# Start-up reordered around chunk 0, all first loads moved to the sync queue, and the high-part split of x moved from GpSimd to ScalarE

A Trainium2 kernel in raw Bass, reviewed for correctness before it was run.

## The reference

~~~python
import numpy as np
import jax
import jax.numpy as jnp
def _softmax(x, axis=-1):
    return jax.nn.softmax(x, axis=axis)
def _gelu(x):
    return jax.nn.gelu(x, approximate=True)
def _silu(x):
    return jax.nn.silu(x)
def _sigmoid(x):
    return jax.nn.sigmoid(x)
def _layernorm(x, axis=-1, eps=1e-05):
    m = jnp.mean(x, axis=axis, keepdims=True)
    v = jnp.var(x, axis=axis, keepdims=True)
    return (x - m) / jnp.sqrt(v + eps)
def _scatter_add(tgt, idx, src, axis=0):
    return tgt.at[idx].add(src)
def _segment_sum(src, seg, n):
    return jax.ops.segment_sum(src, seg, n)
kernel_name = 'mk_cond_resid_d1_seqx_r2_7f8ea8'
def setup_inputs(seed: int=0):
    np.random.seed(seed)
    _w = jnp.asarray
    def _rec_inputs():
        import jax
        import jax.numpy as jnp
        _rk = jax.random.key(seed)
        x = -5.722e-05 + 0.9998 * jax.random.normal(jax.random.fold_in(_rk, 1), (2, 2048, 512), jnp.float32)
        _lenS = 2048 - jax.random.randint(jax.random.fold_in(_rk, 7), (2,), 0, max(1, 2048 // 4) + 1, jnp.int32)
        _lenS2 = 2048 - jax.random.randint(jax.random.fold_in(_rk, 8), (2,), 0, max(1, 2048 // 4) + 1, jnp.int32)
        cond_1024 = -0.0142567 + 1.00875 * jax.random.normal(jax.random.fold_in(_rk, 11), (2, 512), jnp.float32)
        return (x, cond_1024)
    x, cond_1024 = _rec_inputs()
    def _L0_cond_setup():
        import jax, jax.numpy as jnp
        import numpy as np
        MODEL_DIM = 512
        NUM_HEADS = 16
        HEAD_DIM = MODEL_DIM // NUM_HEADS
        BATCH = 16
        KEY_LEN = 2048
        key = jax.random.key(seed)
        ks = jax.random.split(key, 10)
        u = lambda k, shape: jax.random.uniform(k, shape, jnp.float32, -0.5, 0.5)
        return {'hidden_states': jax.random.normal(ks[0], (BATCH, 1, MODEL_DIM), jnp.float32), 'key_value_states': jax.random.normal(ks[1], (BATCH, KEY_LEN, MODEL_DIM), jnp.float32), 'Wq': u(ks[2], (MODEL_DIM, MODEL_DIM)), 'bq': u(ks[3], (MODEL_DIM,)), 'Wk': u(ks[4], (MODEL_DIM, MODEL_DIM)), 'bk': u(ks[5], (MODEL_DIM,)), 'Wv': u(ks[6], (MODEL_DIM, MODEL_DIM)), 'bv': u(ks[7], (MODEL_DIM,)), 'Wo': u(ks[8], (MODEL_DIM, MODEL_DIM)), 'bo': u(ks[9], (MODEL_DIM,))}
    _L0_cond_all = _L0_cond_setup()
    _L0_cond_in = {k: v for k, v in _L0_cond_all.items() if k in ('Wq', 'bq', 'Wk', 'bk', 'Wv', 'bv', 'Wo', 'bo')}
    del _L0_cond_all
    return {'x': x, 'cond_1024': cond_1024, 'L0_cond_Wq': _L0_cond_in['Wq'], 'L0_cond_bq': _L0_cond_in['bq'], 'L0_cond_Wk': _L0_cond_in['Wk'], 'L0_cond_bk': _L0_cond_in['bk'], 'L0_cond_Wv': _L0_cond_in['Wv'], 'L0_cond_bv': _L0_cond_in['bv'], 'L0_cond_Wo': _L0_cond_in['Wo'], 'L0_cond_bo': _L0_cond_in['bo']}
def reference(x, cond_1024, L0_cond_Wq, L0_cond_bq, L0_cond_Wk, L0_cond_bk, L0_cond_Wv, L0_cond_bv, L0_cond_Wo, L0_cond_bo):
    import jax
    import jax.numpy as jnp
    def _L0_cond_ref(hidden_states, key_value_states, Wq, bq, Wk, bk, Wv, bv, Wo, bo):
        import jax, jax.numpy as jnp
        import numpy as np
        MODEL_DIM = 512
        NUM_HEADS = 16
        HEAD_DIM = MODEL_DIM // NUM_HEADS
        BATCH = 16
        KEY_LEN = 2048
        B, K = (key_value_states.shape[0], key_value_states.shape[1])
        H, Dh = (NUM_HEADS, HEAD_DIM)
        q = hidden_states @ Wq.T + bq
        k = key_value_states @ Wk.T + bk
        v = key_value_states @ Wv.T + bv
        q = q.reshape(B, 1, H, Dh).transpose(0, 2, 1, 3)
        k = k.reshape(B, K, H, Dh).transpose(0, 2, 1, 3)
        v = v.reshape(B, K, H, Dh).transpose(0, 2, 1, 3)
        q = q / jnp.sqrt(jnp.asarray(Dh, q.dtype))
        scores = jnp.einsum('bhqd,bhkd->bhqk', q, k)[:, :, 0, :]
        attn = jnp.clip(scores, 0.0, 1.0)
        context = attn[..., None] * v
        context = context.transpose(0, 2, 1, 3).reshape(B, K, H * Dh)
        output = context @ Wo.T + bo
        return output
    x = x + _L0_cond_ref(cond_1024[:, None, :], x, L0_cond_Wq, L0_cond_bq, L0_cond_Wk, L0_cond_bk, L0_cond_Wv, L0_cond_bv, L0_cond_Wo, L0_cond_bo)
    return x
_drawn_inputs = setup_inputs
def setup_inputs(seed=0):
    import zlib
    import numpy as np
    out = dict(_drawn_inputs(seed))
    spreads = {}
    factors = {'L0_cond_bo': 5.945}
    for name, (base, spread) in spreads.items():
        noise = np.random.default_rng([zlib.crc32(name.encode()), seed]).standard_normal(out[name].shape)
        drawn = base * np.exp(spread * noise) if base else spread * noise
        out[name] = jnp.asarray(drawn.astype(out[name].dtype))
    for name, factor in factors.items():
        out[name] = (out[name] * factor).astype(out[name].dtype)
    return out
~~~

## The kernel before

This version passed the check below.

~~~python
from contextlib import ExitStack
import numpy as np
import concourse.bass as bass
from concourse import mybir
P = 128
BATCH = 2
LEN = 2048
D = 512
HEADS = 16
HEAD_DIM = D // HEADS
KT = D // P
MT = D // P
NT = D // P
ROWS = 512
PER_BATCH = LEN // ROWS
CHUNKS = BATCH * PER_BATCH
REP = P // HEADS
CHUNK = KT * ROWS
SCALE = float(HEAD_DIM) ** -0.5
ROW_HI, ROW_LO, ROW_SMALL = 0, HEADS, 2 * HEADS
C_SELECT = 0
C_SAME = C_SELECT + P
C_HEAD = C_SAME + P
C_LO = C_HEAD + HEADS
C_ALL = C_LO + 1
F32 = mybir.dt.float32
F32R = mybir.dt.float32r
ALU = mybir.AluOpType
ACT = mybir.ActivationFunctionType
def build(nc, x_t, wv_t, wo_t, wq_t, wk_t, cond_t, columns, constants, out_t):
    with ExitStack() as ctx:
        def sb(name, shape, dtype=F32):
            return ctx.enter_context(nc.sbuf_tensor(name, shape, dtype))
        def sem(name):
            return ctx.enter_context(nc.semaphore(name))
        x_all = sb("x_all", [P, CHUNKS * CHUNK])
        def staged(chunk):
            return x_all[:, chunk * CHUNK:(chunk + 1) * CHUNK].rearrange("p (t n) -> p t n", t=KT)
        wv_raw, wo_raw, wk_raw, wq_raw = (staged(c) for c in (4, 5, 6, 7))
        x_hi = sb("x_hi", [P, BATCH, KT, ROWS], F32R)
        x_lo = sb("x_lo", [P, BATCH, KT, ROWS], F32R)
        wv_hi = sb("wv_hi", [P, KT, D], F32R)
        wv_lo = sb("wv_lo", [P, KT, D], F32R)
        wo_hi = sb("wo_hi", [P, MT, D], F32R)
        wo_lo = sb("wo_lo", [P, MT, D], F32R)
        a_for_hi = sb("a_for_hi", [P, BATCH, KT, P], F32R)
        a_for_lo = sb("a_for_lo", [P, BATCH, KT, P], F32R)
        select = sb("select", [P, P], F32R)
        score_hi = sb("score_hi", [P, ROWS], F32R)
        score_parts = sb("score_parts", [P, ROWS], F32R)
        relu = sb("relu", [P, ROWS])
        attn = sb("attn", [P, ROWS])
        context = sb("context", [P, MT, ROWS])
        ctx_hi = sb("ctx_hi", [P, BATCH, MT, ROWS], F32R)
        ctx_lo = sb("ctx_lo", [P, BATCH, MT, ROWS], F32R)
        cond = sb("cond", [P, KT, BATCH])
        cols = sb("cols", [P, 4, MT])
        const = sb("const", [P, C_ALL])
        q_sum = sb("q_sum", [P, MT, BATCH])
        q_heads = sb("q_heads", [P, MT, BATCH, HEADS])
        bk_q = sb("bk_q", [P, MT, BATCH])
        c_score = sb("c_score", [P, BATCH])
        bq, bk, bv, bo = (cols[:, n, :] for n in range(4))
        def bank(name):
            return ctx.enter_context(nc.psum_tensor(name, [P, 512], F32))
        v_bank = [bank(f"v_bank{m}") for m in range(MT)]
        o_bank = [bank(f"o_bank{n}") for n in range(2)]
        s_bank = bank("s_bank")
        b_bank = bank("b_bank")
        q_psum = o_bank[0][:, 0:MT * BATCH].rearrange("p (m b) -> p m b", m=MT)
        c_psum = o_bank[0][:, 64:64 + BATCH]
        a_psum = o_bank[1][:, 0:KT * BATCH * HEADS].rearrange("p (k b h) -> p k b h", k=KT, b=BATCH)
        wv_loaded = [sem(f"wv_loaded{k}") for k in range(KT)]
        x0_loaded = [sem(f"x0_loaded{k}") for k in range(KT)]
        small_loaded = sem("small_loaded")
        wq_loaded = sem("wq_loaded")
        wk_loaded = sem("wk_loaded")
        wo_loaded = sem("wo_loaded")
        x_loaded = sem("x_loaded")
        stored = sem("stored")
        wv_hi_ready, wv_lo_ready = sem("wv_hi_ready"), sem("wv_lo_ready")
        wo_hi_ready, wo_lo_ready = sem("wo_hi_ready"), sem("wo_lo_ready")
        q_done, q_sum_ready, q_ready = sem("q_done"), sem("q_sum_ready"), sem("q_ready")
        a_done, c_done = sem("a_done"), sem("c_done")
        zeros_ready, a_hi_ready, a_ready = sem("zeros_ready"), sem("a_hi_ready"), sem("a_ready")
        c_ready, select_ready = sem("c_ready"), sem("select_ready")
        x_hi_ready, x_lo_ready = sem("x_hi_ready"), sem("x_lo_ready")
        score_done, score_hi_ready, score_parts_ready = sem("score_done"), sem("score_hi_ready"), sem("score_parts_ready")
        spread_done, relu_ready, attn_ready = sem("spread_done"), sem("relu_ready"), sem("attn_ready")
        v_done, context_ready = sem("v_done"), sem("context_ready")
        ctx_hi_ready, ctx_lo_ready = sem("ctx_hi_ready"), sem("ctx_lo_ready")
        o_done, out_ready = sem("o_done"), sem("out_ready")
        def wait(eng, semaphore, count):
            if not isinstance(count, int) or count > 0:
                eng.wait_ge(semaphore, count)
        def x_chunk(c, first=0, tiles=KT):
            return x_all[:, bass.ds(c * CHUNK + first * ROWS, tiles * ROWS)]
        block = ctx.enter_context(nc.Block())
        @block.sync
        def _(sp):
            for k in range(KT):
                sp.dma_start(x_chunk(0, k, 1), x_t[0, :, k * ROWS:(k + 1) * ROWS]).then_inc(x0_loaded[k], 16)
            sp.dma_start(wq_raw, wq_t).then_inc(wq_loaded, 16)
            sp.dma_start(wk_raw, wk_t).then_inc(wk_loaded, 16)
            sp.dma_start(x_chunk(1), x_t[1]).then_inc(x_loaded, 16)
            sp.wait_ge(wv_lo_ready, KT)
            sp.wait_ge(wo_lo_ready, MT)
            sp.wait_ge(a_done, 1)
            with sp.Fori(2, CHUNKS) as c:
                sp.wait_ge(x_loaded, 16 * c - 16)
                sp.dma_start(x_chunk(c), x_t[bass.ds(c, 1)].rearrange("a p n -> (a p) n")).then_inc(x_loaded, 16)
            with sp.Fori(0, CHUNKS - 1) as c:
                sp.wait_ge(out_ready, NT * c + NT)
                sp.dma_start(out_t[bass.ds(c, 1)].rearrange("a p n -> (a p) n"), x_chunk(c)).then_inc(stored, 16)
            for n in range(NT):
                sp.wait_ge(out_ready, NT * (CHUNKS - 1) + n + 1)
                sp.dma_start(out_t[CHUNKS - 1, :, n * ROWS:(n + 1) * ROWS], x_chunk(CHUNKS - 1, n, 1)).then_inc(stored, 16)
            sp.wait_ge(stored, 16 * (CHUNKS - 1 + NT))
        @block.tensor
        def _(pe):
            def product(out, w_hi, w_lo, y_hi, y_lo, first, last):
                pe.matmul(out, w_hi, y_hi, start=first, stop=False)
                pe.matmul(out, w_hi, y_lo, start=False, stop=False)
                return pe.matmul(out, w_lo, y_hi, start=False, stop=last)
            def value_tile(b, m, k):
                at = slice(m * P, (m + 1) * P)
                return product(v_bank[m][:, :], wv_hi[:, k, at], wv_lo[:, k, at],
                               x_hi[:, b, k, :], x_lo[:, b, k, :], k == 0, k == KT - 1)
            def scores(c, b):
                wait(pe, x_lo_ready, KT * c + KT)
                wait(pe, score_parts_ready, c)
                for k in range(KT):
                    pe.matmul(s_bank[:, :], a_for_hi[:, b, k, :], x_hi[:, b, k, :], start=k == 0, stop=False)
                    mm = pe.matmul(s_bank[:, :], a_for_lo[:, b, k, :], x_lo[:, b, k, :], start=False, stop=k == KT - 1)
                mm.then_inc(score_done, 1)
            def values(c, b, m):
                wait(pe, context_ready, MT * (c - 1) + m + 1)
                for k in range(KT):
                    mm = value_tile(b, m, k)
                mm.then_inc(v_done, 1)
            def spread(c):
                wait(pe, score_parts_ready, c + 1)
                wait(pe, relu_ready, c)
                pe.matmul(b_bank[:, :], select[:, :], score_parts[:, :], start=True, stop=True).then_inc(spread_done, 1)
            def outputs(c, b):
                wait(pe, ctx_lo_ready, MT * c + MT)
                for n in range(NT):
                    wait(pe, out_ready, NT * c + n - 1)
                    at = slice(n * P, (n + 1) * P)
                    for m in range(MT):
                        mm = product(o_bank[n % 2][:, :], wo_hi[:, m, at], wo_lo[:, m, at],
                                     ctx_hi[:, b, m, :], ctx_lo[:, b, m, :], m == 0, m == MT - 1)
                    mm.then_inc(o_done, 1)
            def step(c, b):
                scores(c, b)
                values(c, b, 0)
                spread(c)
                for m in range(1, MT):
                    values(c, b, m)
                outputs(c - 1, 1 - b)
            for k in range(KT):
                if k == KT - 1:
                    pe.wait_ge(wq_loaded, 16)
                    pe.wait_ge(small_loaded, 48)
                    for m in range(MT):
                        for t in range(KT):
                            mm = pe.matmul(q_psum[:, m, :], wq_raw[:, t, m * P:(m + 1) * P], cond[:, t, :],
                                           start=t == 0, stop=t == KT - 1)
                    mm.then_inc(q_done, 1)
                pe.wait_ge(wv_lo_ready, k + 1)
                pe.wait_ge(x_lo_ready, k + 1)
                for m in range(MT):
                    mm = value_tile(0, m, k)
                    if k == KT - 1:
                        mm.then_inc(v_done, 1)
            pe.wait_ge(wk_loaded, 16)
            pe.wait_ge(q_ready, 2)
            for k in range(KT):
                for m in range(MT):
                    mm = pe.matmul(a_psum[:, k, :, :], wk_raw[:, m, k * P:(k + 1) * P], q_heads[:, m, :, :],
                                   start=m == 0, stop=m == MT - 1)
            mm.then_inc(a_done, 1)
            for m in range(MT):
                mm = pe.matmul(c_psum, const[:, C_SAME:C_SAME + P], bk_q[:, m, :], start=m == 0, stop=m == MT - 1)
            mm.then_inc(c_done, 1)
            pe.wait_ge(a_ready, 2 * BATCH)
            scores(0, 0)
            pe.wait_ge(select_ready, 1)
            spread(0)
            pe.wait_ge(c_ready, 1)
            pe.wait_ge(wo_lo_ready, MT)
            step(1, 1)
            with pe.Fori(0, PER_BATCH - 1) as i:
                for b in range(BATCH):
                    step(2 * i + 2 + b, b)
            outputs(CHUNKS - 1, 1)
        @block.scalar
        def _(act):
            for k in range(KT):
                act.dma_start(wv_raw[:, k, :], wv_t[:, k, :]).then_inc(wv_loaded[k], 16)
            for to, of in ((cond[:, :, :], cond_t), (cols[:, :, :], columns), (const[:, :], constants)):
                act.dma_start(to, of).then_inc(small_loaded, 16)
            act.dma_start(wo_raw, wo_t).then_inc(wo_loaded, 16)
            for k in range(KT):
                act.wait_ge(wv_loaded[k], 16)
                nc.scalar.copy(wv_hi[:, k, :], wv_raw[:, k, :]).then_inc(wv_hi_ready, 1)
            act.wait_ge(wo_loaded, 16)
            for m in range(MT):
                nc.scalar.copy(wo_hi[:, m, :], wo_raw[:, m, :]).then_inc(wo_hi_ready, 1)
            act.wait_ge(c_ready, 1)
            def step(c, b):
                wait(act, score_done, c + 1)
                wait(act, score_parts_ready, c)
                nc.scalar.copy(score_hi[:, :], s_bank[:, :]).then_inc(score_hi_ready, 1)
                wait(act, spread_done, c + 1)
                wait(act, attn_ready, c)
                nc.scalar.activation(relu[:, :], b_bank[:, :], ACT.Relu, bias=c_score[:, b:b + 1]).then_inc(relu_ready, 1)
                for m in range(MT):
                    wait(act, context_ready, MT * c + m + 1)
                    if m == 0:
                        wait(act, o_done, NT * (c - 1))
                    nc.scalar.copy(ctx_hi[:, b, m, :], context[:, m, :]).then_inc(ctx_hi_ready, 1)
            step(0, 0)
            step(1, 1)
            with act.Fori(0, PER_BATCH - 1) as i:
                for b in range(BATCH):
                    step(2 * i + 2 + b, b)
        @block.gpsimd
        def _(pool):
            for k in range(KT):
                pool.wait_ge(x0_loaded[k], 16)
                nc.gpsimd.tensor_copy(x_hi[:, 0, k, :], x_chunk(0, k, 1)).then_inc(x_hi_ready, 1)
            nc.gpsimd.memset(a_for_hi[:, :, :, :].bitcast(F32), 0.0).then_inc(zeros_ready, 1)
            nc.gpsimd.memset(a_for_lo[:, :, :, :].bitcast(F32), 0.0).then_inc(zeros_ready, 1)
            pool.wait_ge(small_loaded, 48)
            nc.gpsimd.tensor_copy(select[:, :], const[:, C_SELECT:C_SELECT + P]).then_inc(select_ready, 1)
            def hi_of_x(c, b):
                pool.wait_ge(x_loaded, 16 * c)
                wait(pool, v_done, MT * (c - 1))
                nc.gpsimd.tensor_copy(x_hi[:, b, :, :], x_chunk(c)).then_inc(x_hi_ready, KT)
            hi_of_x(1, 1)
            with pool.Fori(0, PER_BATCH - 1) as i:
                for b in range(BATCH):
                    hi_of_x(2 * i + 2 + b, b)
        @block.vector
        def _(dve):
            def lo_part(to, of, hi):
                return nc.vector.tensor_tensor(to, of, hi.bitcast(F32), ALU.subtract)
            for k in range(KT):
                dve.wait_ge(wv_hi_ready, k + 1)
                lo_part(wv_lo[:, k, :], wv_raw[:, k, :], wv_hi[:, k, :]).then_inc(wv_lo_ready, 1)
                dve.wait_ge(x_hi_ready, k + 1)
                lo_part(x_lo[:, 0, k, :], x_chunk(0, k, 1), x_hi[:, 0, k, :]).then_inc(x_lo_ready, 1)
            dve.wait_ge(q_done, 1)
            dve.wait_ge(small_loaded, 48)
            nc.vector.tensor_tensor(q_sum[:, :, :], q_psum, bq.unsqueeze(2).to_broadcast([P, MT, BATCH]),
                                    ALU.add).then_inc(q_sum_ready, 1)
            dve.wait_ge(q_sum_ready, 1)
            nc.vector.scalar_tensor_tensor(
                out=q_heads[:, :, :, :].rearrange("p m b h -> p (m b) h"),
                in0=q_sum[:, :, :].rearrange("p m b -> p (m b)").unsqueeze(2).to_broadcast([P, MT * BATCH, HEADS]),
                scalar=SCALE, in1=const[:, C_HEAD:C_HEAD + HEADS].unsqueeze(1).to_broadcast([P, MT * BATCH, HEADS]),
                op0=ALU.mult, op1=ALU.mult).then_inc(q_ready, 1)
            nc.vector.scalar_tensor_tensor(
                out=bk_q[:, :, :], in0=q_sum[:, :, :], scalar=SCALE,
                in1=bk.unsqueeze(2).to_broadcast([P, MT, BATCH]), op0=ALU.mult, op1=ALU.mult).then_inc(q_ready, 1)
            dve.wait_ge(a_done, 1)
            dve.wait_ge(zeros_ready, 2)
            for b in range(BATCH):
                a = a_psum[:, :, b, :]
                hi = a_for_hi[:, b, :, ROW_HI:ROW_HI + HEADS]
                nc.vector.tensor_copy(hi, a).then_inc(a_hi_ready, 1)
                nc.vector.tensor_copy(a_for_hi[:, b, :, ROW_LO:ROW_LO + HEADS], a)
                nc.vector.tensor_copy(a_for_lo[:, b, :, ROW_HI:ROW_HI + HEADS], a)
                nc.vector.tensor_copy(a_for_lo[:, b, :, ROW_LO:ROW_LO + HEADS], a).then_inc(a_ready, 1)
                dve.wait_ge(a_hi_ready, b + 1)
                lo_part(a_for_hi[:, b, :, ROW_SMALL:ROW_SMALL + HEADS], a, hi).then_inc(a_ready, 1)
            dve.wait_ge(c_done, 1)
            nc.vector.tensor_copy(c_score[:, :], c_psum).then_inc(c_ready, 1)
            def split_scores(c):
                wait(dve, score_hi_ready, c + 1)
                wait(dve, spread_done, c)
                nc.vector.scalar_tensor_tensor(
                    out=score_parts[:, :], in0=score_hi[:, :].bitcast(F32), scalar=const[:, C_LO:C_LO + 1],
                    in1=s_bank[:, :], op0=ALU.mult, op1=ALU.add).then_inc(score_parts_ready, 1)
            def lo_of_context(c, b, m):
                wait(dve, ctx_hi_ready, MT * c + m + 1)
                lo_part(ctx_lo[:, b, m, :], context[:, m, :], ctx_hi[:, b, m, :]).then_inc(ctx_lo_ready, 1)
            def contexts(c, b):
                wait(dve, relu_ready, c + 1)
                nc.vector.tensor_scalar(attn[:, :], relu[:, :], 1.0, None, ALU.min).then_inc(attn_ready, 1)
                wait(dve, attn_ready, c + 1)
                for m in range(MT):
                    wait(dve, v_done, MT * c + m + 1)
                    nc.vector.scalar_tensor_tensor(
                        out=context[:, m, :], in0=v_bank[m][:, :], scalar=bv[:, m:m + 1], in1=attn[:, :],
                        op0=ALU.add, op1=ALU.mult).then_inc(context_ready, 1)
                    if m >= 1:
                        lo_of_context(c, b, m - 1)
                lo_of_context(c, b, MT - 1)
            def add_outputs(c):
                for n in range(NT):
                    wait(dve, o_done, NT * c + n + 1)
                    x_tile = x_chunk(c, n, 1)
                    nc.vector.scalar_tensor_tensor(
                        out=x_tile, in0=o_bank[n % 2][:, :], scalar=bo[:, n:n + 1], in1=x_tile,
                        op0=ALU.add, op1=ALU.add).then_inc(out_ready, 1)
            def lo_of_x(c, b):
                wait(dve, x_hi_ready, KT * c + KT)
                lo_part(x_lo[:, b, :, :], x_chunk(c), x_hi[:, b, :, :]).then_inc(x_lo_ready, KT)
            split_scores(0)
            for m in range(MT):
                dve.wait_ge(wo_hi_ready, m + 1)
                lo_part(wo_lo[:, m, :], wo_raw[:, m, :], wo_hi[:, m, :]).then_inc(wo_lo_ready, 1)
            lo_of_x(1, 1)
            contexts(0, 0)
            split_scores(1)
            contexts(1, 1)
            with dve.Fori(0, PER_BATCH - 1) as i:
                for b in range(BATCH):
                    c = 2 * i + 2 + b
                    lo_of_x(c, b)
                    add_outputs(c - 2)
                    split_scores(c)
                    contexts(c, b)
            add_outputs(CHUNKS - 2)
            add_outputs(CHUNKS - 1)
def constant_columns():
    const = np.zeros((P, C_ALL), np.float32)
    p = np.arange(P)
    head = p // REP
    for first in (ROW_HI, ROW_LO, ROW_SMALL):
        const[first:first + HEADS, C_SELECT:C_SELECT + P] = np.arange(HEADS)[:, None] == head[None, :]
    const[:, C_SAME:C_SAME + P] = head[:, None] == head[None, :]
    const[:, C_HEAD:C_HEAD + HEADS] = head[:, None] == np.arange(HEADS)[None, :]
    const[ROW_LO:ROW_LO + HEADS, C_LO] = -1.0
    return const
def by_value_tile(w):
    w = w.reshape(HEADS, MT, REP, *w.shape[1:])
    return np.moveaxis(w, 1, 2).reshape(P, MT, *w.shape[3:])
def kernel(x, cond_1024, L0_cond_Wq, L0_cond_bq, L0_cond_Wk, L0_cond_bk, L0_cond_Wv, L0_cond_bv, L0_cond_Wo,
           L0_cond_bo):
    import concourse.bacc as bacc
    from concourse.bass_utils import run_bass_kernel_spmd
    x, cond, Wq, bq, Wk, bk, Wv, bv, Wo, bo = (
        np.asarray(a) for a in (x, cond_1024, L0_cond_Wq, L0_cond_bq, L0_cond_Wk, L0_cond_bk, L0_cond_Wv,
                                L0_cond_bv, L0_cond_Wo, L0_cond_bo))
    def in_by_out(w):
        w = by_value_tile(w).reshape(P, MT, KT, P)
        return w.transpose(3, 2, 1, 0).reshape(P, KT, D)
    laid = {
        "x_t": x.reshape(BATCH, PER_BATCH, ROWS, KT, P).transpose(1, 0, 4, 3, 2).reshape(CHUNKS, P, CHUNK),
        "wv_t": in_by_out(Wv),
        "wo_t": by_value_tile(Wo.T),
        "wq_t": in_by_out(Wq),
        "wk_t": by_value_tile(Wk),
        "cond_t": cond.reshape(BATCH, KT, P).transpose(2, 1, 0),
        "columns": np.stack([by_value_tile(bq), by_value_tile(bk), by_value_tile(bv), bo.reshape(NT, P).T], axis=1),
        "constants": constant_columns(),
    }
    laid = {name: np.ascontiguousarray(a) for name, a in laid.items()}
    nc = bacc.Bacc("TRN2", target_bir_lowering=False, num_devices=1)
    ins = [nc.dram_tensor(name, a.shape, mybir.dt.from_np(a.dtype), kind="ExternalInput").ap()
           for name, a in laid.items()]
    out = nc.dram_tensor("out_t", (CHUNKS, P, CHUNK), F32, kind="ExternalOutput").ap()
    build(nc, *ins, out)
    r = run_bass_kernel_spmd(nc, [laid], core_ids=[0])
    out = r.results[0]["out_t"].reshape(PER_BATCH, BATCH, P, NT, ROWS)
    return out.transpose(1, 0, 4, 3, 2).reshape(BATCH, LEN, D)
~~~

## The change

The change shortens the start of the kernel. All first loads are issued from one queue in the order the compute needs them, and the first chunk's value products run one K tile at a time between the q, a and c preparations, so that TensorE begins as soon as the first tile of x and Wv has arrived. ScalarE takes over rounding x to its float32r high part, with a separate semaphore for the first chunk's four tiles, and GpSimd keeps only the zero fills and `select`. The split of Wo moves later, to just before the first output product needs it.

~~~diff
--- before.py
+++ after.py
@@ -83,9 +83,11 @@
         q_done, q_sum_ready, q_ready = sem("q_done"), sem("q_sum_ready"), sem("q_ready")
         a_done, c_done = sem("a_done"), sem("c_done")
         zeros_ready, a_hi_ready, a_ready = sem("zeros_ready"), sem("a_hi_ready"), sem("a_ready")
         c_ready, select_ready = sem("c_ready"), sem("select_ready")
-        x_hi_ready, x_lo_ready = sem("x_hi_ready"), sem("x_lo_ready")
+        x0_hi_ready = sem("x0_hi_ready")
+        x_hi_ready = sem("x_hi_ready")
+        x_lo_ready = sem("x_lo_ready")
         score_done, score_hi_ready, score_parts_ready = sem("score_done"), sem("score_hi_ready"), sem("score_parts_ready")
         spread_done, relu_ready, attn_ready = sem("spread_done"), sem("relu_ready"), sem("attn_ready")
         v_done, context_ready = sem("v_done"), sem("context_ready")
         ctx_hi_ready, ctx_lo_ready = sem("ctx_hi_ready"), sem("ctx_lo_ready")
@@ -97,13 +99,21 @@
             return x_all[:, bass.ds(c * CHUNK + first * ROWS, tiles * ROWS)]
         block = ctx.enter_context(nc.Block())
         @block.sync
         def _(sp):
-            for k in range(KT):
+            def x0_and_wv(k):
                 sp.dma_start(x_chunk(0, k, 1), x_t[0, :, k * ROWS:(k + 1) * ROWS]).then_inc(x0_loaded[k], 16)
+                sp.dma_start(wv_raw[:, k, :], wv_t[:, k, :]).then_inc(wv_loaded[k], 16)
+            x0_and_wv(0)
+            for to, of in ((cond[:, :, :], cond_t), (cols[:, :, :], columns), (const[:, :], constants)):
+                sp.dma_start(to, of).then_inc(small_loaded, 16)
             sp.dma_start(wq_raw, wq_t).then_inc(wq_loaded, 16)
+            x0_and_wv(1)
             sp.dma_start(wk_raw, wk_t).then_inc(wk_loaded, 16)
+            x0_and_wv(2)
+            x0_and_wv(3)
             sp.dma_start(x_chunk(1), x_t[1]).then_inc(x_loaded, 16)
+            sp.dma_start(wo_raw, wo_t).then_inc(wo_loaded, 16)
             sp.wait_ge(wv_lo_ready, KT)
             sp.wait_ge(wo_lo_ready, MT)
             sp.wait_ge(a_done, 1)
             with sp.Fori(2, CHUNKS) as c:
@@ -142,8 +152,10 @@
                 wait(pe, score_parts_ready, c + 1)
                 wait(pe, relu_ready, c)
                 pe.matmul(b_bank[:, :], select[:, :], score_parts[:, :], start=True, stop=True).then_inc(spread_done, 1)
             def outputs(c, b):
+                if isinstance(c, int) and c == 0:
+                    pe.wait_ge(wo_lo_ready, MT)
                 wait(pe, ctx_lo_ready, MT * c + MT)
                 for n in range(NT):
                     wait(pe, out_ready, NT * c + n - 1)
                     at = slice(n * P, (n + 1) * P)
@@ -157,23 +169,31 @@
                 spread(c)
                 for m in range(1, MT):
                     values(c, b, m)
                 outputs(c - 1, 1 - b)
-            for k in range(KT):
-                if k == KT - 1:
-                    pe.wait_ge(wq_loaded, 16)
-                    pe.wait_ge(small_loaded, 48)
-                    for m in range(MT):
-                        for t in range(KT):
-                            mm = pe.matmul(q_psum[:, m, :], wq_raw[:, t, m * P:(m + 1) * P], cond[:, t, :],
-                                           start=t == 0, stop=t == KT - 1)
-                    mm.then_inc(q_done, 1)
+            def first_values(k):
+                pe.wait_ge(x0_hi_ready, k + 1)
+                pe.wait_ge(wv_hi_ready, k + 1)
+                at = [slice(m * P, (m + 1) * P) for m in range(MT)]
+                for m in range(MT):
+                    pe.matmul(v_bank[m][:, :], wv_hi[:, k, at[m]], x_hi[:, 0, k, :], start=k == 0, stop=False)
+                pe.wait_ge(x_lo_ready, k + 1)
+                for m in range(MT):
+                    pe.matmul(v_bank[m][:, :], wv_hi[:, k, at[m]], x_lo[:, 0, k, :], start=False, stop=False)
                 pe.wait_ge(wv_lo_ready, k + 1)
-                pe.wait_ge(x_lo_ready, k + 1)
-                for m in range(MT):
-                    mm = value_tile(0, m, k)
+                for m in range(MT):
+                    mm = pe.matmul(v_bank[m][:, :], wv_lo[:, k, at[m]], x_hi[:, 0, k, :], start=False, stop=k == KT - 1)
                     if k == KT - 1:
                         mm.then_inc(v_done, 1)
+            first_values(0)
+            pe.wait_ge(wq_loaded, 16)
+            pe.wait_ge(small_loaded, 48)
+            for m in range(MT):
+                for t in range(KT):
+                    mm = pe.matmul(q_psum[:, m, :], wq_raw[:, t, m * P:(m + 1) * P], cond[:, t, :],
+                                   start=t == 0, stop=t == KT - 1)
+            mm.then_inc(q_done, 1)
+            first_values(1)
             pe.wait_ge(wk_loaded, 16)
             pe.wait_ge(q_ready, 2)
             for k in range(KT):
                 for m in range(MT):
@@ -182,33 +202,31 @@
             mm.then_inc(a_done, 1)
             for m in range(MT):
                 mm = pe.matmul(c_psum, const[:, C_SAME:C_SAME + P], bk_q[:, m, :], start=m == 0, stop=m == MT - 1)
             mm.then_inc(c_done, 1)
+            first_values(2)
             pe.wait_ge(a_ready, 2 * BATCH)
             scores(0, 0)
+            first_values(3)
             pe.wait_ge(select_ready, 1)
             spread(0)
             pe.wait_ge(c_ready, 1)
-            pe.wait_ge(wo_lo_ready, MT)
             step(1, 1)
             with pe.Fori(0, PER_BATCH - 1) as i:
                 for b in range(BATCH):
                     step(2 * i + 2 + b, b)
             outputs(CHUNKS - 1, 1)
         @block.scalar
         def _(act):
             for k in range(KT):
-                act.dma_start(wv_raw[:, k, :], wv_t[:, k, :]).then_inc(wv_loaded[k], 16)
-            for to, of in ((cond[:, :, :], cond_t), (cols[:, :, :], columns), (const[:, :], constants)):
-                act.dma_start(to, of).then_inc(small_loaded, 16)
-            act.dma_start(wo_raw, wo_t).then_inc(wo_loaded, 16)
-            for k in range(KT):
+                act.wait_ge(x0_loaded[k], 16)
+                nc.scalar.copy(x_hi[:, 0, k, :], x_chunk(0, k, 1)).then_inc(x0_hi_ready, 1)
                 act.wait_ge(wv_loaded[k], 16)
                 nc.scalar.copy(wv_hi[:, k, :], wv_raw[:, k, :]).then_inc(wv_hi_ready, 1)
-            act.wait_ge(wo_loaded, 16)
-            for m in range(MT):
-                nc.scalar.copy(wo_hi[:, m, :], wo_raw[:, m, :]).then_inc(wo_hi_ready, 1)
-            act.wait_ge(c_ready, 1)
+            def hi_of_x(c, b):
+                act.wait_ge(x_loaded, 16 * c)
+                wait(act, v_done, MT * (c - 1))
+                nc.scalar.copy(x_hi[:, b, :, :].rearrange("p k n -> p (k n)"), x_chunk(c)).then_inc(x_hi_ready, 1)
             def step(c, b):
                 wait(act, score_done, c + 1)
                 wait(act, score_parts_ready, c)
                 nc.scalar.copy(score_hi[:, :], s_bank[:, :]).then_inc(score_hi_ready, 1)
@@ -219,39 +237,35 @@
                     wait(act, context_ready, MT * c + m + 1)
                     if m == 0:
                         wait(act, o_done, NT * (c - 1))
                     nc.scalar.copy(ctx_hi[:, b, m, :], context[:, m, :]).then_inc(ctx_hi_ready, 1)
+            hi_of_x(1, 1)
+            act.wait_ge(c_ready, 1)
             step(0, 0)
+            act.wait_ge(wo_loaded, 16)
+            for m in range(MT):
+                nc.scalar.copy(wo_hi[:, m, :], wo_raw[:, m, :]).then_inc(wo_hi_ready, 1)
             step(1, 1)
             with act.Fori(0, PER_BATCH - 1) as i:
                 for b in range(BATCH):
+                    hi_of_x(2 * i + 2 + b, b)
                     step(2 * i + 2 + b, b)
         @block.gpsimd
         def _(pool):
-            for k in range(KT):
-                pool.wait_ge(x0_loaded[k], 16)
-                nc.gpsimd.tensor_copy(x_hi[:, 0, k, :], x_chunk(0, k, 1)).then_inc(x_hi_ready, 1)
             nc.gpsimd.memset(a_for_hi[:, :, :, :].bitcast(F32), 0.0).then_inc(zeros_ready, 1)
             nc.gpsimd.memset(a_for_lo[:, :, :, :].bitcast(F32), 0.0).then_inc(zeros_ready, 1)
             pool.wait_ge(small_loaded, 48)
             nc.gpsimd.tensor_copy(select[:, :], const[:, C_SELECT:C_SELECT + P]).then_inc(select_ready, 1)
-            def hi_of_x(c, b):
-                pool.wait_ge(x_loaded, 16 * c)
-                wait(pool, v_done, MT * (c - 1))
-                nc.gpsimd.tensor_copy(x_hi[:, b, :, :], x_chunk(c)).then_inc(x_hi_ready, KT)
-            hi_of_x(1, 1)
-            with pool.Fori(0, PER_BATCH - 1) as i:
-                for b in range(BATCH):
-                    hi_of_x(2 * i + 2 + b, b)
         @block.vector
         def _(dve):
             def lo_part(to, of, hi):
                 return nc.vector.tensor_tensor(to, of, hi.bitcast(F32), ALU.subtract)
-            for k in range(KT):
+            def first_lo(k):
+                dve.wait_ge(x0_hi_ready, k + 1)
+                lo_part(x_lo[:, 0, k, :], x_chunk(0, k, 1), x_hi[:, 0, k, :]).then_inc(x_lo_ready, 1)
                 dve.wait_ge(wv_hi_ready, k + 1)
                 lo_part(wv_lo[:, k, :], wv_raw[:, k, :], wv_hi[:, k, :]).then_inc(wv_lo_ready, 1)
-                dve.wait_ge(x_hi_ready, k + 1)
-                lo_part(x_lo[:, 0, k, :], x_chunk(0, k, 1), x_hi[:, 0, k, :]).then_inc(x_lo_ready, 1)
+            first_lo(0)
             dve.wait_ge(q_done, 1)
             dve.wait_ge(small_loaded, 48)
             nc.vector.tensor_tensor(q_sum[:, :, :], q_psum, bq.unsqueeze(2).to_broadcast([P, MT, BATCH]),
                                     ALU.add).then_inc(q_sum_ready, 1)
@@ -263,8 +277,9 @@
                 op0=ALU.mult, op1=ALU.mult).then_inc(q_ready, 1)
             nc.vector.scalar_tensor_tensor(
                 out=bk_q[:, :, :], in0=q_sum[:, :, :], scalar=SCALE,
                 in1=bk.unsqueeze(2).to_broadcast([P, MT, BATCH]), op0=ALU.mult, op1=ALU.mult).then_inc(q_ready, 1)
+            first_lo(1)
             dve.wait_ge(a_done, 1)
             dve.wait_ge(zeros_ready, 2)
             for b in range(BATCH):
                 a = a_psum[:, :, b, :]
@@ -274,8 +289,10 @@
                 nc.vector.tensor_copy(a_for_lo[:, b, :, ROW_HI:ROW_HI + HEADS], a)
                 nc.vector.tensor_copy(a_for_lo[:, b, :, ROW_LO:ROW_LO + HEADS], a).then_inc(a_ready, 1)
                 dve.wait_ge(a_hi_ready, b + 1)
                 lo_part(a_for_hi[:, b, :, ROW_SMALL:ROW_SMALL + HEADS], a, hi).then_inc(a_ready, 1)
+            first_lo(2)
+            first_lo(3)
             dve.wait_ge(c_done, 1)
             nc.vector.tensor_copy(c_score[:, :], c_psum).then_inc(c_ready, 1)
             def split_scores(c):
                 wait(dve, score_hi_ready, c + 1)
@@ -305,17 +322,17 @@
                     nc.vector.scalar_tensor_tensor(
                         out=x_tile, in0=o_bank[n % 2][:, :], scalar=bo[:, n:n + 1], in1=x_tile,
                         op0=ALU.add, op1=ALU.add).then_inc(out_ready, 1)
             def lo_of_x(c, b):
-                wait(dve, x_hi_ready, KT * c + KT)
+                wait(dve, x_hi_ready, c)
                 lo_part(x_lo[:, b, :, :], x_chunk(c), x_hi[:, b, :, :]).then_inc(x_lo_ready, KT)
             split_scores(0)
+            lo_of_x(1, 1)
+            contexts(0, 0)
+            split_scores(1)
             for m in range(MT):
                 dve.wait_ge(wo_hi_ready, m + 1)
                 lo_part(wo_lo[:, m, :], wo_raw[:, m, :], wo_hi[:, m, :]).then_inc(wo_lo_ready, 1)
-            lo_of_x(1, 1)
-            contexts(0, 0)
-            split_scores(1)
             contexts(1, 1)
             with dve.Fori(0, PER_BATCH - 1) as i:
                 for b in range(BATCH):
                     c = 2 * i + 2 + b
~~~

## The check

The check is the build for the chip, then a run in the instruction-level simulator with its race detector on. The run must end, and the outputs must be finite and agree with the reference within bounds. The ways it can end:

A. it passes
B. a data race: two accesses to the same memory (SBUF, PSUM or DRAM) that nothing orders, a PSUM bank conflict among them
C. a semaphore race: a wait that different increments can meet, or an increment or clear that is not ordered with a wait and can change what the wait sees
D. deadlock or hang: instructions wait on each other for ever, whether the build finds the cycle, the simulator stops, or the run times out
E. NaN or inf turns up in an output or on the way
F. wrong values: finite, but they differ from the reference by more than the check allows
G. a read of memory that was never written or still holds another tile's data, or an access out of bounds
H. the build refuses the kernel: no space, an operand or instruction that the hardware rules do not allow, or a check of the builder such as low-precision accumulation
I. the chip stops the program with an error

## The review, before the run

**Start-up order, the riskiest area.** Four in-order streams now interleave.
- ScalarE runs all four `x0_hi_ready`/`wv_hi_ready` pairs, waiting only on loads.
- VectorE runs `first_lo(0)`, q, `first_lo(1)`, the a split, `first_lo(2)`, `first_lo(3)`, then c.
- TensorE runs `first_values(0)`, q, `first_values(1)`, a, c, `first_values(2)`, `scores(0, 0)`, `first_values(3)`, `spread(0)`.
- `first_values(1)` needs `x_lo_ready` 2, which follows `q_done` on VectorE; TensorE has already issued q.
- `scores(0, 0)` needs `x_lo_ready` 4. `first_lo(3)` and the VectorE waits ahead of it need nothing that comes after those scores, so there is no cycle.
- ScalarE's `c_ready` wait follows `hi_of_x(1, 1)`, which needs only `x_loaded` 16.

**Wo moved later.** ScalarE copies `wo_hi` after `step(0, 0)`. VectorE computes `wo_lo` after `split_scores(1)`, which needs ScalarE's `step(1, 1)`, itself after the copies. TensorE waits in `outputs` under `c == 0`, and `step(1, 1)` passes the integer 0. SP holds chunk 2 until `wo_lo_ready` 4. Nothing before that point reads chunk 2, so this only delays the load.

**Steady loop on ScalarE.** `hi_of_x(c)` now sits behind `step(c-1)`.
- `step(c-1)` needs contexts and values of chunk c-1 and `o_done` 4(c-2). None of these needs chunk c.
- TensorE's `outputs(c-1)` inside step c needs `add_outputs(c-1)`, which follows `lo_of_x(c+1)` on VectorE. That needs ScalarE's `hi_of_x(c+1)`, after its step c. Step c's context needs only values issued before `outputs(c-1)`. No cycle.

**Counts.**
- `x_hi_ready` gains 1 per chunk from chunk 1, and `wait(dve, x_hi_ready, c)` matches.
- `x_lo_ready` gets 4 from `first_lo`, then 4 per chunk, matching `KT * c + KT`.
- `v_done` reaches 4 at the end of `first_values(3)`.
- `small_loaded` gets 48 from three loads, and every wait asks for the full 48.
- `x_loaded` cannot be met by a later DMA: SP waits `16 * c - 16` before issuing chunk c.

**Reuse of x_hi and x_lo.** ScalarE rewrites `x_hi[:, b]` after `v_done >= 4(c-1)`. For c=2, TensorE's last reads of chunk 0 are `scores(0, 0)` and `first_values(3)`, and the fourth `v_done` increment follows both. VectorE's reads come before them through `x_lo_ready`. The `x_lo` writes inherit the order through `x_hi_ready`.

**Staging overlap.** Chunks 4 to 7 hold the raw weights. `wv_lo_ready`, `wo_lo_ready` and `a_done` cover every ScalarE, VectorE and TensorE reader; q's reads come before `a_done` in TensorE order.

**PSUM.**
- The four `v_bank` groups stay open across q, a, c and the scores, but those use other banks. The Trainium skill's PSUM page limits a start's clearing to the output's own bank. Start is set only at k=0 and stop at k=3.
- q and c share `o_bank[0]`, ordered by `q_ready`. `c_ready` guards its later reuse by `outputs`.
- `a_psum` is released by `a_ready` 4.
- ScalarE and VectorE reads of `s_bank` are ordered by `score_hi_ready`.

**Operands.** `nc.scalar.copy(x_hi[...].rearrange(...), x_chunk(c))` matches [128, 2048] on both sides. A register-held slice is new on ScalarE, though GpSimd and VectorE already used this expression. float32r output from a ScalarE copy was already used for `wv_hi` and `ctx_hi`, so hi/lo accuracy should hold. `const`, `cond` and `cols` are covered by `small_loaded` directly.

**Numerics.** The same three products are summed, with no term lost or repeated.

**Least trusted.** The ScalarE `hi_of_x` with a dynamic input, and its place between steps. Its waits and shapes all close.

Chances: A 89%, B 3%, C 1%, D 3%, E 0.5%, F 1%, G 0.5%, H 1.5%, I 0.5%.
Forecast: A.

## The result

The version passed the check.

## Which parts matter

Each of these was run through the same check:

- the change without its part at lines 146 to 188 (from `wait(pe, ctx_lo_ready, MT * c + MT)`) of the kernel before: deadlocked ("DeadlockException: Deadlock detected! / simulate(): machine quiescent with 5 timeline(s) still parked — deadlock: /   core 0 I-1140: parked on SemWait { wait: SyncWait { sync_type: semaphore, id: 96, ant_name: Some("barrier_Pool_Activation_PE_DVE_SP_gather"), wait_mode: sem_ge_imm, wait_value: Some(4), wait_reg: None }, receive_overhead_ns: 8 }")

## Why

The version passed, and one run shows a part that the rest of the change needs. With the TensorE part (lines 146 to 188 of the kernel before) left out, the kernel deadlocked.

**The q hand-over between TensorE and VectorE.** In the passing version TensorE runs `first_values(0)`, then the q matmuls with `mm.then_inc(q_done, 1)`, then `first_values(1)`. VectorE runs `first_lo(0)`, then `dve.wait_ge(q_done, 1)` and the q arithmetic, then `first_lo(1)`. The orders agree: q needs nothing from VectorE beyond tile 0, and TensorE needs tile 1 only after q has been issued.

In the run without the part, VectorE keeps that order, while TensorE is back on the old loop, which issues q only at `if k == KT - 1`. At k = 1 TensorE waits for `wv_lo_ready` 2. The second increment comes from `first_lo(1)`, behind VectorE's wait on `q_done`. TensorE would raise `q_done` only at k = 3, so each waits for the other.

By the code, ScalarE would then stand at `act.wait_ge(c_ready, 1)`, SP at `sp.wait_ge(wv_lo_ready, KT)`, and GpSimd, its own work done, presumably at the barrier that the message names. With TensorE and VectorE that makes five, which fits "5 timeline(s) still parked". The message prints only one of them, on a barrier semaphore, so the exact waits come from the code.

**The later q, a and c work.** `q_ready` reaches 2 before `first_lo(1)`. `a_done` is raised before `first_values(2)` on TensorE and awaited before `first_lo(2)` on VectorE. `scores(0, 0)` needs `x_lo_ready` 4, and `first_lo(3)` needs nothing that comes after those scores.

**Wo.** VectorE writes `wo_lo` after `split_scores(1)`, which needs the scores that TensorE computes in `step(1, 1)`. The old wait in front of `step(1, 1)` would close a cycle there (not run alone). Dropping it without a substitute would also be unsafe: `ctx_lo_ready` reaches 4 in `contexts(0, 0)`, before VectorE writes any of `wo_lo`. The new `pe.wait_ge(wo_lo_ready, MT)` under `c == 0` in `outputs` orders that read. A version lacking only this wait was not run. The run above deadlocks earlier and does not test it.

**Counts.** `x_hi_ready` now gains 1 per chunk from chunk 1, and VectorE waits for `c`. Keeping `KT * c + KT` would ask for 8 at chunk 1 and hang (not run). `x_lo_ready` gets 4 in all from `first_lo` and then 4 per chunk, so TensorE's `KT * c + KT` still matches.

**Reuse of x_hi.** ScalarE rewrites chunk 0's half for chunk 2 after `v_done` 4. Those increments sit on the last matmuls of `first_values(3)`, issued after `scores(0, 0)`. ScalarE has also passed `score_done` 1 in `step(0, 0)`.

**PSUM.** The four `v_bank` groups stay open across q, a, c and the scores, which write `o_bank` and `s_bank`. Start is set only at k = 0. A start on another bank cannot clear their written bits, as the Trainium skill's "PSUM — Partial Sum Buffer" page states.

**Not settled.** No run isolates ScalarE's `hi_of_x`, the reordered loads or the later Wo split. No timing is shown.

## On a chip

A simulator pass does not show whether the new order shortens the start on a chip, nor how float32r rounding on ScalarE behaves there; nothing shown covers either. The order of `scores(0, 0)` before the `v_done` increments rests on matmuls completing in program order, which the Trainium skill's "TensorE: Matmul & The Clock Gate" page reports from traces.

## The review in hindsight

The forecast was right. The deciding step was: "`first_values(1)` needs `x_lo_ready` 2, which follows `q_done` on VectorE; TensorE has already issued q." The run without the TensorE part breaks exactly this relation, and it deadlocks. The review also ranked the start-up order first among the risks.

One point was thinner than it should have been. On Wo, the review says that TensorE waits under `c == 0`, but not why the wait is needed. VectorE finishes `ctx_lo` for chunk 0 before it writes `wo_lo`, so the neighbouring `ctx_lo_ready` wait does not cover it.

The place of least trust was given as ScalarE's `hi_of_x`. The only run with a part left out concerns the pairing of TensorE's and VectorE's start-up orders; no run tests `hi_of_x` alone, so nothing shown confirms or contradicts that choice.

## What to carry to other kernels

When start-up work on several in-order engines is interleaved anew, write the streams side by side and check for each wait that its increment does not stand behind a wait for something that the waiter issues only after its own wait, directly or through another engine. The orders of two engines that exchange results have to be checked together: here the new VectorE order with the old TensorE order deadlocked.
